# Layered recurrent attention on two sequences, gated by routed experts

A Trainium2 kernel in raw Bass, and a series of changes to it. Each change is traced through the code, then its result is given.

A first block loads the tokens, normalises them, transposes them into `res`, splits that state into `res_h` and `res_l`, and computes the routing weights `cwT`. The second block walks the experts in pairs: PE forms two up projections per 512-token chunk in alternating `a_ps` and `c_ps` banks, Scalar applies Silu, Vector multiplies and weights, and PE accumulates the down projection in `y`, with counting semaphores between the engines. The third block runs one stage per layer and sequence and a closing one; each stage but the first and the last does the attention of one sequence while it finishes the residual, norm and feed-forward work of the other. There `state_l` counts rewritten states, and `z_ready`, `exp_done`, `phi_done` and `wo_done` pass tiles between PE, Scalar and Vector. A last block multiplies `res` by `gate`, transposes back, adds `x` and stores.

## The inputs

The reference program's inputs, by name, type and shape:

~~~text
L0_attn_x: float32 [2, 1024, 128]
L0_attn_Wq: float32 [8, 16, 128, 64]
L0_attn_bq: float32 [8, 16, 64]
L0_attn_Wk: float32 [8, 16, 128, 64]
L0_attn_bk: float32 [8, 16, 64]
L0_attn_Wv: float32 [8, 16, 128, 64]
L0_attn_bv: float32 [8, 16, 64]
L0_attn_Wo: float32 [8, 1024, 128]
L0_attn_bo: float32 [8, 128]
L0_attn_ln1_s: float32 [8, 128]
L0_attn_ln1_b: float32 [8, 128]
L0_attn_W1: float32 [8, 128, 512]
L0_attn_b1: float32 [8, 512]
L0_attn_W2: float32 [8, 512, 128]
L0_attn_b2: float32 [8, 128]
L0_attn_ln2_s: float32 [8, 128]
L0_attn_ln2_b: float32 [8, 128]
L0_ffn_gw: float32 [128, 32]
L0_ffn_gb: float32 [32]
L0_ffn_w1: float32 [32, 128, 64]
L0_ffn_b1: float32 [32, 64]
L0_ffn_w3: float32 [32, 128, 64]
L0_ffn_b3: float32 [32, 64]
L0_ffn_w2: float32 [32, 64, 128]
L0_ffn_b2: float32 [32, 128]
L0_ffn_sw1: float32 [128, 128]
L0_ffn_sb1: float32 [128]
L0_ffn_sw3: float32 [128, 128]
L0_ffn_sb3: float32 [128]
L0_ffn_sw2: float32 [128, 128]
L0_ffn_sb2: float32 [128]
~~~

## The kernel

This version passes the check below. Parts that the changes do not touch are left out, as marked.

~~~python
from contextlib import ExitStack
import numpy as np
import concourse.bass as bass
from concourse import mybir
ALU = mybir.AluOpType
ACT = mybir.ActivationFunctionType
AXX = mybir.AxisListType.X
F32 = mybir.dt.float32
F32R = mybir.dt.float32r
P = 128
LN_EPS = 1e-6
Z_EPS = 1e-6
IN_EPS = 1e-5
TINY = 1e-38
EXP_LN = "natural_log_exp_and_others"
def at_least(engine, semaphore, value):
    if isinstance(value, int) and value <= 0:
        return
    engine.wait_ge(semaphore, value)
def over(ap, axis, shape):
    return ap.unsqueeze(axis).broadcast_to(shape)
def recurrent_attention_gated_by_experts(nc: bass.Bass, t: dict, out: bass.AP):
    x_in = t["L0_attn_x"]
    SEQS, S, D = x_in.shape
    LAYERS, HEADS, _, HK = t["L0_attn_Wq"].shape
    FF = t["L0_attn_W1"].shape[2]
    EXPERTS, _, INTER = t["L0_ffn_w1"].shape
    T = SEQS * S
    TB = T // P
    CB = HEADS * HK // P
    FB = FF // P
    PAIRS = EXPERTS // 2
    N = 512
    CHUNKS = T // N
    GROUPS, PER_GROUP, TOP_GROUPS, TOP = 8, EXPERTS // 8, 4, 4
    STAGES = SEQS * LAYERS
    assert D == P and SEQS == 2 and S == 2 * N and 2 * INTER == P and CB == 8 and FB == 4
    x_tokens = x_in.rearrange("n s d -> (n s) d").rearrange("(b p) d -> p b d", p=P)
    out_tokens = out.rearrange("n s d -> (n s) d").rearrange("(b p) d -> p b d", p=P)
    weights_by_pair = nc.dram_tensor("expert_weights", [EXPERTS, T], F32, kind="Internal").ap()
    with ExitStack() as whole:
        def sb(name, shape, dtype=F32, ctx=whole):
            return ctx.enter_context(nc.sbuf_tensor(name, shape, dtype))
        def sem(name, ctx=whole):
            return ctx.enter_context(nc.semaphore(name))
# ... lines 46 to 50 left out
        x = sb("x", [P, TB, P])
        res = sb("res", [P, SEQS, S])
        res_h = sb("res_h", [P, SEQS, S], F32R)
        res_l = sb("res_l", [P, SEQS, S], F32R)
        gate = sb("gate", [P, T])
        rows_qk = sb("rows_qk", [P, P])
        rows_v1 = sb("rows_v1", [P, P])
        rows_misc = sb("rows_misc", [P, P])
        NF, NG = 5 * CB, FB + 6
        table_f = sb("table_f", [P, LAYERS, 5, CB])
        table_g = sb("table_g", [P, LAYERS, NG])
        moe_b13 = sb("moe_b13", [P, PAIRS + 1, 2])
        moe_sb2 = sb("moe_sb2", [P, 1])
        cwT = sb("cwT", [EXPERTS, T])
        with ExitStack() as c:
# ... lines 66 to 93 left out
            ps = [c.enter_context(nc.psum_tensor(f"ps{k}", [P, N], F32)) for k in range(8)]
# ... lines 95 to 102 left out
            ROWS = []
# ... lines 104 to 121 left out
            MISC = r
            mark = {}
            @block.vector
            def _(v):
                n = [0]
                def done(ins, name=None):
                    ins.then_inc(dve, 1)
                    n[0] += 1
                    if name:
                        mark[name] = n[0]
                    v.wait_ge(dve, n[0])
                def tt(o, a, b, op, name=None):
                    done(v.tensor_tensor(o, a, b, op), name)
                def ts(o, a, s1, s2, op0, op1=ALU.bypass, name=None):
                    done(v.tensor_scalar(o, a, s1, s2, op0, op1), name)
# ... lines 137 to 162 left out
                at += LAYERS * FB
                done(v.tensor_copy(moe_b13[:, 0:PAIRS, 0], rows[:, at:at + PAIRS]))
                at += PAIRS
                done(v.tensor_copy(moe_b13[:, 0:PAIRS, 1], rows[:, at:at + PAIRS]))
                at += PAIRS
                done(v.tensor_copy(table_g[:, :, 0:6], rows[:, at:at + 6 * LAYERS].rearrange("p (k l) -> p l k", l=LAYERS)))
                at += 6 * LAYERS
                done(v.tensor_copy(moe_b13[:, PAIRS, :], rows[:, at:at + 2]))
                done(v.tensor_copy(moe_sb2[:, :], rows[:, at + 2:at + 3]))
                for q in range(CHUNKS):
                    s, h = q // 2, q % 2 * N
                    v.wait_ge(turned, 2 + q)
                    done(v.tensor_copy(res[:, s, h:h + N], ps[1 + q][:, :]), f"state{q}")
                for s in range(SEQS):
                    done(v.tensor_copy(res_h[:, s, :], res[:, s, :]))
                    tt(res_l[:, s, :], res[:, s, :], res_h[:, s, :].bitcast(F32), ALU.subtract)
# ... lines 179 to 182 left out
                tt(lg[:, :, :], logits, over(gb[:, :], 1, per), ALU.add)
                done(v.tensor_reduce(col[:, :], lg[:, :, :], AXX, ALU.max))
                tt(lg[:, :, :], lg[:, :, :], over(col[:, :], 2, per), ALU.subtract, name="logits")
                v.wait_ge(exp_ready, 1)
# ... lines 187 to 189 left out
                fours = prob[:, :, :].rearrange("p b (g k) -> p (b g) k", k=PER_GROUP)
                tt(hi2[:, :, :], fours[:, :, 0:2], fours[:, :, 2:4], ALU.max)
                tt(lo2[:, :, :], fours[:, :, 0:2], fours[:, :, 2:4], ALU.min)
                tt(first[:, :], hi2[:, :, 0], hi2[:, :, 1], ALU.max)
                tt(second[:, :], hi2[:, :, 0], hi2[:, :, 1], ALU.min)
                tt(lo2[:, :, 0], lo2[:, :, 0], lo2[:, :, 1], ALU.max)
                tt(second[:, :], second[:, :], lo2[:, :, 0], ALU.max)
                tt(score[:, :, :].rearrange("p b g -> p (b g)"), first[:, :], second[:, :], ALU.add)
                by = [P, TB, GROUPS, GROUPS]
# ... lines 199 to 210 left out
                for b in range(TB):
                    done(v.max(best[:, b, :], masked[:, b, :]))
                least = best[:, :, TOP - 1:TOP].broadcast_to(per)
                real = slice(EXPERTS, 2 * EXPERTS)
# ... lines 215 to 229 left out
            def _(sp):
                for q in range(4):
                    sp.dma_start(x[:, 4 * q:4 * q + 4, :], x_tokens[:, 4 * q:4 * q + 4, :]).then_inc(x_in_sem, 16)
                sp.dma_start(gw[:, :], t["L0_ffn_gw"]).then_inc(gate_in, 16)
                sp.dma_start(gb[:, :], t["L0_ffn_gb"].rearrange("(a e) -> a e", a=1).broadcast_to([P, EXPERTS]))\
                    .then_inc(gate_in, 16)
                sp.wait_ge(columns_ready, CHUNKS)
                sp.dma_start(weights_by_pair, cwT[:, :]).then_inc(stored, 16)
                sp.wait_ge(stored, 16)
            @block.gpsimd
            def _(pool):
                pool.memset(ident[:, :], 0.0).then_inc(consts, 1)
                pool.memset(average[:, :], 1.0 / P).then_inc(consts, 1)
                pool.memset(ones[:, :], 1.0).then_inc(consts, 1)
                pool.memset(ln_eps[:, :], LN_EPS).then_inc(consts, 1)
                pool.memset(earlier[:, :, :], 1.0).then_inc(consts, 1)
                pool.memset(rows_misc[:, :], 0.0).then_inc(consts, 1)
                for k in range(2):
                    pool.memset(tie[k][:, :, :], 0.0).then_inc(consts, 1)
                pool.wait_ge(consts, 8)
                pool.affine_select(out=ident[:, :], in_=ident[:, :], compare_op=ALU.not_equal, fill=1.0, base=0,
                                   pattern=[[-1, P]], channel_multiplier=1).then_inc(consts, 1)
                pool.affine_select(out=earlier[:, :, :], in_=earlier[:, :, :], compare_op=ALU.is_gt, fill=0.0,
                                   base=0, pattern=[[1, GROUPS], [-1, GROUPS]], channel_multiplier=0)\
                    .then_inc(consts, 1)
            @block.scalar
            def _(sc):
                sc.wait_ge(consts, 8)
                for tile, row, ap in ROWS:
                    sc.dma_start(tile[row:row + ap.shape[0], :], ap).then_inc(rows_in, 16)
                sc.wait_ge(dve, mark["var"])
                sc.activation(root[:, :], var[:, :], ACT.Sqrt).then_inc(root_ready, 1)
                sc.wait_ge(dve, mark["logits"])
                sc.activation(prob[:, :, :], lg[:, :, :], ACT.Exp).then_inc(exp_ready, 1)
                for q in range(CHUNKS):
                    sc.wait_ge(turned, 3 + CHUNKS + q)
                    sc.activation(cwT[:, q * N:(q + 1) * N], ps[q if q else 6][0:EXPERTS, :], ACT.Copy)\
                        .then_inc(columns_ready, 1)
            @block.tensor
            def _(pe):
                pe.wait_ge(consts, 9)
                pe.wait_ge(rows_in, 16 * len(ROWS))
                pe.transpose(ps[0][:, 0:P], rows_qk[:, :], ident[:, :])
                pe.transpose(ps[0][:, P:2 * P], rows_v1[:, :], ident[:, :])
                pe.transpose(ps[0][:, 2 * P:3 * P], rows_misc[:, :], ident[:, :]).then_inc(turned, 1)
                pe.wait_ge(dve, mark["normed"])
                for q in range(CHUNKS):
                    for b in range(4):
                        ins = pe.transpose(ps[1 + q][:, b * P:(b + 1) * P], xc[:, 4 * q + b, :], ident[:, :])
                    ins.then_inc(turned, 1)
                pe.wait_ge(gate_in, 32)
                pe.wait_ge(dve, mark[f"state{CHUNKS - 1}"])
                for b in range(TB):
                    ins = pe.matmul(ps[5][:, b * EXPERTS:(b + 1) * EXPERTS],
                                    res[:, b // 8, (b % 8) * P:(b % 8 + 1) * P], gw[:, :], start=True, stop=True)
                ins.then_inc(turned, 1)
                pe.wait_ge(dve, mark["weights"])
                for q in range(CHUNKS):
                    for b in range(4):
                        ins = pe.transpose(ps[q if q else 6][0:EXPERTS, b * P:(b + 1) * P], cw[:, 4 * q + b, :],
                                           ident[:, :])
                    ins.then_inc(turned, 1)
        with ExitStack() as c:
# ... lines 293 to 302 left out
            y = [c.enter_context(nc.psum_tensor(f"y{q}", [P, N], F32)) for q in range(CHUNKS)]
            a_ps = [c.enter_context(nc.psum_tensor(f"a_ps{k}", [P, N], F32)) for k in range(2)]
            c_ps = [c.enter_context(nc.psum_tensor(f"c_ps{k}", [P, N], F32)) for k in range(2)]
# ... lines 306 to 312 left out
            silu_ready = sem("silu_ready", c)
            prod_ready = sem("product_ready", c)
            hid_ready = sem("hidden_ready", c)
            down_done = sem("hidden_used", c)
            gate_ready = sem("gate_ready", c)
            block = c.enter_context(nc.Block())
            LOOPS = PAIRS // 2
            w1d, w3d, w2d = (t[f"L0_ffn_{n}"] for n in ("w1", "w3", "w2"))
            @block.sync
            def _(sp):
                def load(pair, k, used):
                    at_least(sp, split_ready, used[0])
                    for m, w in enumerate((w1d, w3d)):
                        sp.dma_start(raw[k][:, m, :].rearrange("d (e k) -> d e k", e=2),
                                     w[bass.ds(2 * pair, 2), :, :].rearrange("e d k -> d e k")).then_inc(raw_in[k], 16)
                    at_least(sp, down_done, used[1])
                    sp.dma_start(w2[k][:, :], w2d[bass.ds(2 * pair, 2), :, :].rearrange("e k d -> (e k) d"))\
                        .then_inc(w2_in[k], 16)
                    at_least(sp, hid_ready, used[1])
                    for e in range(2):
                        sp.dma_start(share[k][e * INTER:(e + 1) * INTER, :],
                                     weights_by_pair[bass.ds(2 * pair + e, 1), :].broadcast_to([INTER, T]))\
                            .then_inc(share_in[k], 16)
                sp.dma_start(b2[:, :], t["L0_ffn_b2"]).then_inc(b2_in, 16)
                load(0, 0, (0, 0))
                load(1, 1, (0, 0))
                with sp.Fori(0, LOOPS - 1) as i:
                    load(2 * i + 2, 0, (2 * i + 1, 8 * i + 4))
                    load(2 * i + 3, 1, (2 * i + 2, 8 * i + 8))
                sp.wait_ge(split_ready, PAIRS - 1)
                sp.dma_start(raw[0][:, 0, :], t["L0_ffn_sw1"]).then_inc(raw_in[0], 16)
                sp.dma_start(raw[0][:, 1, :], t["L0_ffn_sw3"]).then_inc(raw_in[0], 16)
                sp.wait_ge(down_done, 4 * PAIRS - 4)
                sp.dma_start(w2[0][:, :], t["L0_ffn_sw2"]).then_inc(w2_in[0], 16)
            @block.tensor
            def _(pe):
                def up(k, q, n, w_first):
                    if q == 0:
                        pe.wait_ge(split_ready, w_first)
                    s, h = q // 2, slice(q % 2 * N, q % 2 * N + N)
                    for m, bank in enumerate((a_ps[q % 2], c_ps[q % 2])):
                        pe.matmul(bank[:, :], w13_h[k][:, m, :], res_h[:, s, h], start=True, stop=False)
                        pe.matmul(bank[:, :], w13_h[k][:, m, :], res_l[:, s, h], start=False, stop=False)
                        ins = pe.matmul(bank[:, :], w13_l[k][:, m, :], res_h[:, s, h], start=False, stop=True)
                    ins.then_inc(up_ready, 1)
                def down(k, q, n, loads, last=False):
                    if q == 0:
                        pe.wait_ge(w2_in[k], 16 * loads)
                    pe.wait_ge(prod_ready if last else hid_ready, n + 1)
                    pe.matmul(y[q][:, :], w2[k][:, :], hid[q % 2][:, :], start=False, stop=last).then_inc(down_done, 1)
                pe.wait_ge(b2_in, 16)
                for q in range(CHUNKS):
                    pe.matmul(y[q][:, :], b2[:, :], cwT[:, q * N:(q + 1) * N], start=True, stop=False)
                up(0, 0, 0, 1)
                with pe.Fori(0, LOOPS) as i:
                    for m in range(8):
                        k1, q1 = (m + 1) // 4 % 2, (m + 1) % 4
                        up(k1, q1, 8 * i + m + 1, 2 * i + 1 + (m + 1) // 4)
                        down(m // 4, m % 4, 8 * i + m, i + 1)
                for q in range(CHUNKS):
                    if q < 3:
                        up(0, q + 1, 4 * PAIRS + q + 1, PAIRS + 1)
                    down(0, q, 4 * PAIRS + q, LOOPS + 1, last=True)
            @block.scalar
            def _(sc):
                def silu(k, q, n, pair):
                    if q == 0:
                        sc.wait_ge(split_ready, pair + 1)
                    sc.wait_ge(up_ready, n + 1)
                    sc.activation(act_a[q % 2][:, :], a_ps[q % 2][:, :], ACT.Silu,
                                  bias=b13[k][:, 0:1]).then_inc(silu_ready, 1)
                with sc.Fori(0, LOOPS) as i:
                    for m in range(8):
                        silu(m // 4, m % 4, 8 * i + m, 2 * i + m // 4)
                for q in range(CHUNKS):
                    silu(0, q, 4 * PAIRS + q, PAIRS)
                for q in range(CHUNKS):
                    if q == 0:
                        sc.wait_ge(down_done, 4 * PAIRS + CHUNKS)
                    sc.activation(gate[:, q * N:(q + 1) * N], y[q][:, :], ACT.Silu, bias=moe_sb2[:, 0:1])\
                        .then_inc(gate_ready, 1)
            @block.vector
            def _(v):
                def split(k, pair, loads):
                    v.wait_ge(raw_in[k], 32 * loads)
                    at_least(v, up_ready, 4 * (pair - 1))
                    v.tensor_scalar(b13[k][:, :], moe_b13[:, bass.ds(pair, 1), :].rearrange("p l k -> p (l k)"), 0.0, None,
                                    ALU.add).then_inc(bias_placed, 1)
                    v.wait_ge(bias_placed, pair + 1)
                    v.tensor_copy(w13_h[k][:, :, :], raw[k][:, :, :]).then_inc(upper_ready, 1)
                    v.wait_ge(upper_ready, pair + 1)
                    v.tensor_tensor(w13_l[k][:, :, :], raw[k][:, :, :], w13_h[k][:, :, :].bitcast(F32),
                                    ALU.subtract).then_inc(split_ready, 1)
                def product(q, n, k, loads, shared=False):
                    v.wait_ge(silu_ready, n + 1)
                    o = hid[q % 2] if shared else prod[q % 2]
                    v.scalar_tensor_tensor(out=o[:, :], in0=c_ps[q % 2][:, :], scalar=b13[k][:, 1:2],
                                           in1=act_a[q % 2][:, :], op0=ALU.add, op1=ALU.mult)\
                        .then_inc(prod_ready, 1)
                    if shared:
                        return
                    v.wait_ge(prod_ready, n + 1)
                    if q == 0:
                        v.wait_ge(share_in[k], 32 * loads)
                    v.tensor_tensor(hid[q % 2][:, :], o[:, :], share[k][:, q * N:(q + 1) * N], ALU.mult)\
                        .then_inc(hid_ready, 1)
                split(0, 0, 1)
                with v.Fori(0, LOOPS) as i:
                    for m in range(8):
                        if m == 0:
                            split(1, 2 * i + 1, i + 1)
                        product(m % 4, 8 * i + m, m // 4, i + 1)
                        if m == 5:
                            split(0, 2 * i + 2, i + 2)
                for q in range(CHUNKS):
                    product(q, 4 * PAIRS + q, 0, 0, shared=True)
        with ExitStack() as c:
            raw = [sb(f"qkv_raw{g}", [P, 3, S // 2], F32, c) for g in range(2)]
            wh = [sb(f"qkv_h{g}", [P, 3, S // 2], F32R, c) for g in range(2)]
            wl = [sb(f"qkv_l{g}", [P, 3, S // 2], F32R, c) for g in range(2)]
            wo = [sb(f"wo{g}", [P, 4, P], F32, c) for g in range(2)]
            wg = [sb(f"wo_scaled{s}", [P, CB, P], F32, c) for s in range(SEQS)]
            w1 = sb("ff1", [P, FF], F32, c)
            w2 = sb("ff2", [P, FB, P], F32, c)
            par_f = [sb(f"par_f{s}", [P, 5, CB], F32, c) for s in range(SEQS)]
            par_g = [sb(f"par_g{s}", [P, NG], F32, c) for s in range(SEQS)]
            ek, eq = sb("exp_k", [P, S], F32, c), sb("exp_q", [P, S], F32, c)
            phi_k = sb("phi_k", [P, S], F32, c)
            phi_q = [sb(f"phi_q{k}", [P, S], F32, c) for k in range(2)]
            lnq = sb("ln_q", [P, S], F32, c)
            miss = [sb(f"miss{k}", [P, S], F32, c) for k in range(2)]
            sum_k = [sb(f"sum_k{k}", [P, 1], F32, c) for k in range(2)]
            sum_kv = [sb(f"sum_kv{k}", [P, 1], F32, c) for k in range(2)]
            scale = [sb(f"scale{k}", [P, 1], F32, c) for k in range(2)]
            inv = [sb(f"inv{k}", [P, 1], F32, c) for k in range(2)]
            mean_v = [sb(f"mean_v{k}", [P, 1], F32, c) for k in range(2)]
            bias_y = sb("bias_y", [P, 1], F32, c)
            g_act = sb("g_act", [P, S], F32, c)
            r_sum = sb("r_sum", [P, S], F32, c)
            centred = sb("centred", [P, S], F32, c)
            square = sb("square", [P, S], F32, c)
# ... lines 454 to 456 left out
            z = [c.enter_context(nc.psum_tensor(f"z{k}", [P, S], F32)) for k in range(2)]
            yp = c.enter_context(nc.psum_tensor("yp", [P, S], F32))
            gp = c.enter_context(nc.psum_tensor("gp", [P, S], F32))
# ... lines 460 to 477 left out
            centred_ready, copied, squared, var_ready = (sem(n, c) for n in (
                "centred_ready", "centred_copied", "squared", "variance_ready"))
            ln_var, rstd_ready, normed = sem("ln_variance", c), sem("rstd_ready", c), sem("normed", c)
            state_ready = sem("state_ready", c)
            state_h, state_l = sem("state_upper_ready", c), sem("state_split", c)
            up_ready, hid_ready = sem("ff_up_ready", c), sem("ff_hidden_ready", c)
            down_ready, gelu_down = sem("ff_down_ready", c), sem("gelu_down_ready", c)
            block = c.enter_context(nc.Block())
            LOOPS = LAYERS - 1
            BO, B2, S1, _, S2, _, FF1 = range(7)
            @block.sync
            def _(sp):
                wq, wk, wv, wod = (t[f"L0_attn_{n}"] for n in ("Wq", "Wk", "Wv", "Wo"))
                def qkv(layer, g):
                    for m, w in enumerate((wk, wv, wq)):
                        heads = w[bass.ds(layer, 1), g * HEADS // 2:(g + 1) * HEADS // 2, :, :]
                        sp.dma_start(raw[g][:, m, :].rearrange("d (h k) -> d h k", k=HK),
                                     heads.rearrange("l h d k -> d (l h) k")).then_inc(raw_in[g], 16)
                def output(layer, g):
                    rows = wod[bass.ds(layer, 1), g * 4 * P:(g + 1) * 4 * P, :]
                    sp.dma_start(wo[g][:, :, :], rows.rearrange("l (c p) d -> p (l c) d", p=P)).then_inc(wo_in[g], 16)
                def ff(layer):
                    sp.dma_start(w1[:, :], t["L0_attn_W1"][bass.ds(layer, 1), :, :].rearrange("l d f -> (l d) f"))\
                        .then_inc(ff_in, 16)
                    sp.dma_start(w2[:, :, :], t["L0_attn_W2"][bass.ds(layer, 1), :, :]
                                 .rearrange("l (c p) d -> p (l c) d", p=P)).then_inc(ff_in, 16)
                for g in range(2):
                    qkv(0, g)
                for g in range(2):
                    output(0, g)
                ff(0)
                with sp.Fori(0, LOOPS) as i:
                    for g in range(2):
                        sp.wait_ge(w_split[g], 3 * (i + 1))
                        qkv(i + 1, g)
                    for g in range(2):
                        sp.wait_ge(wg_ready, 16 * i + 12 + 4 * g)
                        output(i + 1, g)
                    sp.wait_ge(down_ready, 2 * i + 2)
                    ff(i + 1)
            @block.tensor
            def _(pe):
                def project(s, u, j, m):
                    n = 3 * u + m
                    at_least(pe, *((kv_done, u), (phi_done, 2 * u), (phi_done, 2 * u + 1))[m])
                    zt, g = z[(3 * j + m) % 2], j // 4
                    cols = slice(j % 4 * P, j % 4 * P + P)
                    h, l = wh[g][:, m, cols], wl[g][:, m, cols]
                    for k in range(2):
                        at = slice(k * N, (k + 1) * N)
                        pe.matmul(zt[:, at], h, res_h[:, s, at], start=True, stop=False)
                        pe.matmul(zt[:, at], h, res_l[:, s, at], start=False, stop=False)
                        ins = pe.matmul(zt[:, at], l, res_h[:, s, at], start=False, stop=True)
                    ins.then_inc(z_ready, 1)
                def output(s, u, j):
                    pe.wait_ge(miss_ready, u + 1)
                    pe.wait_ge(wg_ready, u + 1)
                    for k in range(2):
                        at = slice(k * N, (k + 1) * N)
                        ins = pe.matmul(yp[:, at], wg[s][:, j, :], miss[j % 2][:, at], start=(j == 0),
                                        stop=(j == CB - 1))
                    ins.then_inc(wo_done, 1)
                def across(matrix, operand, ready):
                    for k in range(2):
                        at = slice(k * N, (k + 1) * N)
                        ins = pe.matmul(gp[:, at], matrix[:, :], operand[:, at], start=True, stop=True)
                    ins.then_inc(ready, 1)
                def up(n, k):
                    b, half = k // 2, k % 2
                    if k < 2:
                        pe.wait_ge(ln_var, 2 * n - 1)
                    else:
                        pe.wait_ge(hid_ready, 8 * (n - 1) + k - 1)
                    at = slice(half * N, (half + 1) * N)
                    pe.matmul(gp[:, at], w1[:, b * P:(b + 1) * P], mid[:, at], start=True, stop=True)\
                        .then_inc(up_ready, 1)
                def stage(n, s, layer=0, following=None, attention=True, rest=True):
                    for j in range(CB):
                        u = 8 * n + j
                        if attention:
                            if s == 0 and j % 4 == 0:
                                pe.wait_ge(w_split[j // 4], 3 * (layer_of(n) + 1))
                            if j == 0:
                                pe.wait_ge(state_l, n + 1)
                            project(s, u, j, 0)
                        if rest and j == 3:
                            pe.wait_ge(squared, 2 * n - 1)
                            pe.wait_ge(copied, 2 * n - 1)
                            across(average, square, var_ready)
                        if rest and j == 4:
                            pe.wait_ge(ff_in, 32 * (layer + 1))
                            pe.wait_ge(state_ready, 2 * n - 1)
                            for k in range(4):
                                up(n, k)
                        if rest and j == 7:
                            pe.wait_ge(squared, 2 * n)
                            pe.wait_ge(copied, 2 * n)
                            across(average, square, var_ready)
                        if attention:
                            project(s, u, j, 1)
                        if rest and j == 2:
                            pe.wait_ge(sum_ready, 2 * n - 1)
                            across(centre, r_sum, centred_ready)
                        if rest and j == 5:
                            pe.wait_ge(hid_ready, 8 * n)
                            for k in range(2):
                                at = slice(k * N, (k + 1) * N)
                                for b in range(FB):
                                    ins = pe.matmul(gp[:, at], w2[:, b, :], hid[:, b, at], start=(b == 0),
                                                    stop=(b == FB - 1))
                            ins.then_inc(down_ready, 1)
                        if rest and j == 6:
                            pe.wait_ge(sum_ready, 2 * n)
                            across(centre, r_sum, centred_ready)
                        if attention:
                            project(s, u, j, 2)
                        if j < 2 and rest:
                            output(1 - s, u - 2, CB - 2 + j)
                        elif j >= 2 and attention:
                            if j == 2:
                                at_least(pe, gelu_y, n)
                            output(s, u - 2, j - 2)
                        if rest and j == 1:
                            for b in range(CB):
                                ins = pe.matmul(gp[:, 0:1], wg[1 - s][:, b, :], ones[:, 0:1], start=(b == 0),
                                                stop=(b == CB - 1))
                            ins.then_inc(const_ready, 1)
                        if rest and j == 4:
                            for k in range(4, 8):
                                up(n, k)
                def layer_of(n):
                    return 0 if isinstance(n, int) else here[0]
                here = [None]
                stage(0, 0, rest=False)
                with pe.Fori(0, LOOPS) as i:
                    here[0] = i + 1
                    stage(2 * i + 1, 1, i)
                    stage(2 * i + 2, 0, i)
                stage(STAGES - 1, 1, LAYERS - 1)
                stage(STAGES, 0, LAYERS - 1, attention=False)
            @block.scalar
            def _(sc):
                def exponent(s, u, j, m, out_tile, read_by):
                    sc.wait_ge(z_ready, 3 * u + m + 1)
                    if j == 0 and m == 0:
                        sc.wait_ge(par_f_ready, stage_count[0] + 1)
                    at_least(sc, phi_done, read_by)
                    sc.activation(out_tile[:, :], z[(3 * j + m) % 2][:, :], ACT.Exp,
                                  bias=par_f[s][:, 1 if m == 0 else 0, j:j + 1]).then_inc(exp_done, 1)
                def logarithm(u, j):
                    sc.wait_ge(scale_ready, u + 1)
                    sc.wait_ge(phi_q_ready, u + 1)
                    at_least(sc, miss_ready, u)
                    sc.activation(lnq[:, :], phi_q[j % 2][:, :], ACT.Ln, scale=scale[j % 2][:, 0:1], bias=1.0)\
                        .then_inc(ln_done, 1)
                def negated(u, j):
                    sc.wait_ge(ln_done, u + 1)
                    at_least(sc, wo_done, u - 1)
                    sc.activation(miss[j % 2][:, :], lnq[:, :], ACT.Exp, scale=-1.0).then_inc(miss_ready, 1)
                def gelu_hidden(n, s, k):
# ... lines 638 to 642 left out
                def norm_rstd(count):
                    sc.wait_ge(var_ready, count)
                    sc.activation(rstd[:, :], gp[:, :], ACT.Ln, bias=ln_eps[:, 0:1]).then_inc(ln_var, 1)
                    sc.wait_ge(ln_var, count)
                    sc.activation(rstd[:, :], rstd[:, :], ACT.Exp, scale=-0.5).then_inc(rstd_ready, 1)
                def copy_centred(count):
                    sc.wait_ge(centred_ready, count)
                    sc.activation(centred[:, :], gp[:, :], ACT.Copy).then_inc(copied, 1)
                stage_count = [0]
                def stage(n, s, attention=True, rest=True):
                    stage_count[0] = n
                    for j in range(CB):
# ... lines 655 to 690 left out
                sc.preload_act_table_set(EXP_LN)
                stage(0, 0, rest=False)
                with sc.Fori(0, LOOPS) as i:
                    stage(2 * i + 1, 1)
                    stage(2 * i + 2, 0)
                stage(STAGES - 1, 1)
                stage(STAGES, 0, attention=False)
            @block.vector
            def _(v):
                def split(g, m, layer):
                    v.wait_ge(raw_in[g], 48 * (layer + 1))
                    v.tensor_copy(wh[g][:, m, :], raw[g][:, m, :]).then_inc(w_upper[g], 1)
                    v.wait_ge(w_upper[g], 3 * layer + m + 1)
                    v.tensor_tensor(wl[g][:, m, :], raw[g][:, m, :], wh[g][:, m, :].bitcast(F32),
                                    ALU.subtract).then_inc(w_split[g], 1)
                def feature_map(u, j, m, e, s, o, total):
                    q = 0 if m == 0 else 1
                    v.wait_ge(exp_done, 2 * u + q + 1)
                    v.tensor_scalar(e[:, :], e[:, :], 1.0, -1.0 if q else 0.0, ALU.min, ALU.add).then_inc(capped, 1)
                    v.wait_ge(capped, 2 * u + q + 1)
                    v.scalar_tensor_tensor(out=o[:, :], in0=z[(3 * j + m) % 2][:, :],
                                           scalar=par_f[s][:, 3 if m == 0 else 0, j:j + 1], in1=e[:, :],
                                           op0=ALU.add, op1=ALU.max, accum_out=total).then_inc(phi_done, 1)
                def add_one(u, o):
                    v.wait_ge(phi_done, 2 * u + 2)
                    v.tensor_scalar(o[:, :], o[:, :], 1.0, None, ALU.add).then_inc(phi_q_ready, 1)
                def add_residual(a, b, ready, count, to):
                    v.wait_ge(ready, to)
                    v.tensor_tensor(r_sum[:, :], a, b, ALU.add).then_inc(sum_ready, 1)
                def square_centred(count):
                    v.wait_ge(copied, count)
                    v.tensor_tensor(square[:, :], centred[:, :], centred[:, :], ALU.mult).then_inc(squared, 1)
# ... lines 723 to 729 left out
                def scale_output(s, u, j):
                    v.wait_ge(mean_v_ready, u + 1)
                    v.tensor_scalar(wg[s][:, j, :], wo[j // 4][:, j % 4, :], mean_v[j % 2][:, 0:1], None,
                                    ALU.mult).then_inc(wg_ready, 1)
                def stage(n, s, layer=0, following=None, attention=True, rest=True):
                    p = 1 - s
                    for j in range(CB):
# ... lines 737 to 746 left out
                                v.wait_ge(wo_in[j // 4], 16 * (following + 1))
                            scale_output(s, u - 1, j - 1)
                        if rest and j == 2:
                            v.wait_ge(const_ready, n)
                            v.wait_ge(par_g_ready, n)
                            v.tensor_scalar(bias_y[:, :], gp[:, 0:1], par_g[p][:, BO:BO + 1], None, ALU.add)\
                                .then_inc(bias_ready, 1)
                        if attention:
                            v.wait_ge(z_ready, 3 * u + 2)
                            v.wait_ge(phi_done, 2 * u + 1)
                            v.tensor_tensor_reduce(phi_k[:, :], phi_k[:, :], z[(3 * j + 1) % 2][:, :], 1.0, 0.0,
                                                   ALU.mult, ALU.add, sum_kv[k][:, 0:1]).then_inc(kv_done, 1)
                            at_least(v, ln_done, u - 1)
                            v.tensor_scalar(scale[k][:, :], sum_k[k][:, :], 1.0 / Z_EPS, None, ALU.mult)\
                                .then_inc(scale_ready, 1)
                            v.tensor_scalar(inv[k][:, :], sum_k[k][:, :], TINY, None, ALU.max).then_inc(guarded, 1)
                        if rest and j == 2:
                            add_residual(g_act[:, :], res[:, p, :], gelu_y, 2 * n - 1, n)
                        if rest and j == 6:
                            add_residual(g_act[:, :], mid[:, :], gelu_down, 2 * n, n)
                        if attention:
                            v.wait_ge(guarded, u + 1)
                            v.reciprocal(inv[k][:, :], inv[k][:, :]).then_inc(inv_ready, 1)
                            at_least(v, ln_done, u - 1)
                            feature_map(u, j, 2, eq, s, phi_q[k], None)
                            add_one(u, phi_q[k])
                            v.wait_ge(inv_ready, u + 1)
                            v.wait_ge(kv_done, u + 1)
                            v.scalar_tensor_tensor(out=mean_v[k][:, :], in0=sum_kv[k][:, :], scalar=inv[k][:, 0:1],
                                                   in1=par_f[s][:, 4, j:j + 1], op0=ALU.mult, op1=ALU.add)\
                                .then_inc(mean_v_ready, 1)
                        if rest and j == 2:
                            square_centred(2 * n - 1)
                        if rest and j == 3:
                            finish_norm(2 * n - 1, p, S1, mid[:, :])
                        if rest and j == 6:
                            square_centred(2 * n)
                        if rest and j == 7:
                            finish_norm(2 * n, p, S2, res[:, p, :])
                            v.wait_ge(state_ready, 2 * n)
                            v.tensor_copy(res_h[:, p, :], res[:, p, :]).then_inc(state_h, 1)
                            v.wait_ge(state_h, n)
                            v.tensor_tensor(res_l[:, p, :], res[:, p, :], res_h[:, p, :].bitcast(F32), ALU.subtract)\
                                .then_inc(state_l, 1)
                        if attention and j == 4 and following is not None:
                            v.tensor_copy(par_f[p][:, :, :], table_f[:, bass.ds(following, 1), :, :]
                                          .rearrange("p l k c -> p (l k) c")).then_inc(par_f_ready, 1)
                        if attention and s == 1 and 4 <= j < 7 and following is not None:
                            if j == 4:
                                v.wait_ge(z_ready, 3 * u)
                            split(0, j - 4, following)
                        if attention and s == 0 and j < 3:
                            split(1, j, following)
                v.sem_inc(state_l, SEQS)
                v.tensor_copy(par_f[0][:, :, :], table_f[:, 0, :, :]).then_inc(par_f_ready, 1)
                for m in range(3):
                    split(0, m, 0)
                stage(0, 0, following=0, rest=False)
                with v.Fori(0, LOOPS) as i:
                    stage(2 * i + 1, 1, i, i + 1)
                    stage(2 * i + 2, 0, i, i + 1)
                stage(STAGES - 1, 1, LAYERS - 1)
                stage(STAGES, 0, LAYERS - 1, attention=False)
        with ExitStack() as c:
            prod = sb("gated", [P, T], F32, c)
            back = [c.enter_context(nc.psum_tensor(f"back{q}", [P, N], F32)) for q in range(CHUNKS)]
            gated, turned = sem("gated_ready", c), sem("turned_back", c)
            added, stored = sem("output_ready", c), sem("output_stored", c)
            block = c.enter_context(nc.Block())
            @block.vector
            def _(v):
                for q in range(CHUNKS):
                    at = slice(q * N, (q + 1) * N)
                    v.tensor_tensor(prod[:, at], res[:, q // 2, q % 2 * N:(q % 2 + 1) * N], gate[:, at], ALU.mult)\
                        .then_inc(gated, 1)
                for q in range(CHUNKS):
                    v.wait_ge(turned, q + 1)
                    v.tensor_tensor(x[:, 4 * q:4 * q + 4, :], x[:, 4 * q:4 * q + 4, :],
                                    back[q][:, :].rearrange("p (b d) -> p b d", d=P), ALU.add).then_inc(added, 1)
            @block.tensor
            def _(pe):
                for q in range(CHUNKS):
                    pe.wait_ge(gated, q + 1)
                    for b in range(4):
                        at = slice((4 * q + b) * P, (4 * q + b + 1) * P)
                        ins = pe.transpose(back[q][:, b * P:(b + 1) * P], prod[:, at], ident[:, :])
                    ins.then_inc(turned, 1)
            @block.sync
            def _(sp):
                for q in range(CHUNKS):
                    sp.wait_ge(added, q + 1)
                    sp.dma_start(out_tokens[:, 4 * q:4 * q + 4, :], x[:, 4 * q:4 * q + 4, :]).then_inc(stored, 16)
                sp.wait_ge(stored, 16 * CHUNKS)
INPUTS = ["L0_attn_x"] + [f"L0_attn_{n}" for n in (
# ... lines 841 to 843 left out
def kernel(**inputs):
    import concourse.bacc as bacc
    from concourse.bass_utils import run_bass_kernel_spmd
    nc = bacc.Bacc("TRN2", target_bir_lowering=False, num_devices=1)
    arrays, tensors = {}, {}
    for name in INPUTS:
        a = np.ascontiguousarray(inputs[name])
        arrays[f"in_{name}"] = a
        tensors[name] = nc.dram_tensor(f"in_{name}", a.shape, mybir.dt.from_np(a.dtype), kind="ExternalInput").ap()
    x = arrays["in_L0_attn_x"]
    out = nc.dram_tensor("out", x.shape, mybir.dt.from_np(x.dtype), kind="ExternalOutput").ap()
# ... lines 855 to 857 left out
~~~

## The check

Each version is built for the chip and then run in the instruction-level simulator with its race detector on. The run must end, and the outputs must be finite and agree with the reference within bounds. A version can fail by a data race (a PSUM bank conflict among them), a semaphore race, a deadlock, NaN or inf, wrong values, a read of memory that it has not written, or a refusal by the build. The simulator fills memory that was never written with NaN and refuses most reads of bytes that still belong to an earlier tile.

## Change 1, to the kernel above

~~~diff
--- before.py
+++ after.py
@@ -598,6 +598,7 @@
                                 at_least(pe, gelu_y, n)
                             output(s, u - 2, j - 2)
                         if rest and j == 1:
+                            at_least(pe, ln_var, 2 * n - 2)
                             for b in range(CB):
                                 ins = pe.matmul(gp[:, 0:1], wg[1 - s][:, b, :], ones[:, 0:1], start=(b == 0),
                                                 stop=(b == CB - 1))
@@ -797,7 +798,6 @@
                             split(0, j - 4, following)
                         if attention and s == 0 and j < 3:
                             split(1, j, following)
-                v.sem_inc(state_l, SEQS)
                 v.tensor_copy(par_f[0][:, :, :], table_f[:, 0, :, :]).then_inc(par_f_ready, 1)
                 for m in range(3):
                     split(0, m, 0)
~~~

The change makes the tensor engine wait on ln_var before the ones matmul into gp[:, 0:1], and deletes the vector engine's opening v.sem_inc(state_l, SEQS). Two things are to be checked: whether ln_var reaches 2 * n - 2 without depending on that matmul, and whether state_l can reach n + 1 before project first runs in each stage.

`norm_rstd` raises `ln_var` once per call, behind `sc.wait_ge(var_ready, count)`. PE issues `across(average, square, var_ready)` at `j == 3` and `j == 7` of every stage with `rest`, from stage 1 on. The `across` that brings `var_ready` to 2n - 2 is therefore at `j == 7` of stage n - 1, ahead of the ones matmul of stage n; for n = 1 the value is 0. The tensor work behind this count does not include that matmul.

With `v.sem_inc(state_l, SEQS)` gone, `state_l` starts at 0 and rises with the `tensor_tensor` into `res_l[:, p, :]` under `if rest and j == 7`. Vector's stage 0 has `rest=False`, so the first increment lies in stage 1. PE at n = 0 meets `pe.wait_ge(state_l, n + 1)`, a wait for 1, ahead of `project(s, u, j, 0)`.

PE holds, so `z_ready` stays 0. Scalar's `exponent` needs 1 there before it raises `exp_done`. Vector's stage 0 needs `v.wait_ge(z_ready, 3 * u + 2)`, which is 2. Vector never leaves stage 0, and the increment in stage 1 never comes: a deadlock.

Verdict: it deadlocks.

Result: the version deadlocked.

~~~text
DeadlockException: Deadlock detected!
simulate(): machine quiescent with 42 timeline(s) still parked — deadlock:
  core 0 I-2016: parked on SemWait { wait: SyncWait { sync_type: semaphore, id: 135, ant_name: Some("z_ready"), wait_mode: sem_ge_imm, wait_value: Some(1), wait_reg: None }, receive_overhead_ns: 4 }
  core 0 I-2837: parked on SemWait { wait: SyncWait { sync_type: semaphore, id: 137, ant_name: Some("exp_done"), wait_mode: sem_ge_imm, wait_value: Some(1), wait_reg: None }, receive_overhead_ns: 7 }
  core 0 I-2839: parked on DeviceAcquire { device: Engine { engine: DVE, component: WAIT_STAGE }, role: OTHER, parts: DeviceParts { mask: 65535, mode: 0 } }
  core 0 I-2841: parked on DeviceAcquire { device: Engine { engine: DVE, component: WAIT_STAGE }, role: OTHER, parts: DeviceParts { mask: 65535, mode: 0 } }
[cut]
~~~

## Change 2, to the kernel above

~~~diff
--- before.py
+++ after.py
@@ -349,6 +349,7 @@
                 def up(k, q, n, w_first):
                     if q == 0:
                         pe.wait_ge(split_ready, w_first)
+                    at_least(pe, prod_ready, n - 1)
                     s, h = q // 2, slice(q % 2 * N, q % 2 * N + N)
                     for m, bank in enumerate((a_ps[q % 2], c_ps[q % 2])):
                         pe.matmul(bank[:, :], w13_h[k][:, m, :], res_h[:, s, h], start=True, stop=False)
@@ -375,7 +376,7 @@
                     down(0, q, 4 * PAIRS + q, LOOPS + 1, last=True)
             @block.scalar
             def _(sc):
-                def silu(k, q, n, pair):
+                def silu(k, q, n, pair, free):
                     if q == 0:
                         sc.wait_ge(split_ready, pair + 1)
                     sc.wait_ge(up_ready, n + 1)
@@ -383,9 +384,9 @@
                                   bias=b13[k][:, 0:1]).then_inc(silu_ready, 1)
                 with sc.Fori(0, LOOPS) as i:
                     for m in range(8):
-                        silu(m // 4, m % 4, 8 * i + m, 2 * i + m // 4)
-                for q in range(CHUNKS):
-                    silu(0, q, 4 * PAIRS + q, PAIRS)
+                        silu(m // 4, m % 4, 8 * i + m, 2 * i + m // 4, 8 * i + max(m - 1, 0))
+                for q in range(CHUNKS):
+                    silu(0, q, 4 * PAIRS + q, PAIRS, 4 * PAIRS + q - 1)
                 for q in range(CHUNKS):
                     if q == 0:
                         sc.wait_ge(down_done, 4 * PAIRS + CHUNKS)
@@ -403,9 +404,10 @@
                     v.wait_ge(upper_ready, pair + 1)
                     v.tensor_tensor(w13_l[k][:, :, :], raw[k][:, :, :], w13_h[k][:, :, :].bitcast(F32),
                                     ALU.subtract).then_inc(split_ready, 1)
-                def product(q, n, k, loads, shared=False):
+                def product(q, n, k, loads, free, shared=False):
                     v.wait_ge(silu_ready, n + 1)
                     o = hid[q % 2] if shared else prod[q % 2]
+                    at_least(v, down_done, free)
                     v.scalar_tensor_tensor(out=o[:, :], in0=c_ps[q % 2][:, :], scalar=b13[k][:, 1:2],
                                            in1=act_a[q % 2][:, :], op0=ALU.add, op1=ALU.mult)\
                         .then_inc(prod_ready, 1)
@@ -421,11 +423,11 @@
                     for m in range(8):
                         if m == 0:
                             split(1, 2 * i + 1, i + 1)
-                        product(m % 4, 8 * i + m, m // 4, i + 1)
+                        product(m % 4, 8 * i + m, m // 4, i + 1, 8 * i + max(m - 1, 0))
                         if m == 5:
                             split(0, 2 * i + 2, i + 2)
                 for q in range(CHUNKS):
-                    product(q, 4 * PAIRS + q, 0, 0, shared=True)
+                    product(q, 4 * PAIRS + q, 0, 0, 4 * PAIRS + q - 1, shared=True)
         with ExitStack() as c:
             raw = [sb(f"qkv_raw{g}", [P, 3, S // 2], F32, c) for g in range(2)]
             wh = [sb(f"qkv_h{g}", [P, 3, S // 2], F32R, c) for g in range(2)]
@@ -558,7 +560,7 @@
                             if s == 0 and j % 4 == 0:
                                 pe.wait_ge(w_split[j // 4], 3 * (layer_of(n) + 1))
                             if j == 0:
-                                pe.wait_ge(state_l, n + 1)
+                                at_least(pe, state_l, n - 1)
                             project(s, u, j, 0)
                         if rest and j == 3:
                             pe.wait_ge(squared, 2 * n - 1)
@@ -598,6 +600,7 @@
                                 at_least(pe, gelu_y, n)
                             output(s, u - 2, j - 2)
                         if rest and j == 1:
+                            at_least(pe, ln_var, 2 * n - 2)
                             for b in range(CB):
                                 ins = pe.matmul(gp[:, 0:1], wg[1 - s][:, b, :], ones[:, 0:1], start=(b == 0),
                                                 stop=(b == CB - 1))
@@ -797,7 +800,6 @@
                             split(0, j - 4, following)
                         if attention and s == 0 and j < 3:
                             split(1, j, following)
-                v.sem_inc(state_l, SEQS)
                 v.tensor_copy(par_f[0][:, :, :], table_f[:, 0, :, :]).then_inc(par_f_ready, 1)
                 for m in range(3):
                     split(0, m, 0)
~~~

The change adds waits on prod_ready, down_done and ln_var, gives silu a free argument it does not use, and deletes v.sem_inc(state_l, SEQS) while lowering the state_l wait to n - 1. Two things are to be checked: whether state_l at n - 1 means res_h and res_l of sequence s are rewritten, and whether silu overwrites act_a only after product has read it.

`state_l` now starts at 0 and gains 1 per stage with `rest`, at `j == 7`, on the write of `res_l[:, p, :]` that follows `res_h[:, p, :]`. After stage n - 1 it stands at n - 1, and `p` there is the sequence `s` of stage n. Stage 0 passes -1, so `at_least` returns; stage 1 asks for 0 and reads the first block's split; stage 2 asks for 1, given by stage 1. The wait marks exactly the needed rewrite.

`silu` n writes `act_a[q % 2]`, last read by product n - 2. It waits for `up_ready` n + 1, raised by the last matmul of `up` n, and that matmul stands behind `at_least(pe, prod_ready, n - 1)`. Each product raises `prod_ready` once, so products 0 to n - 2 have read their buffers.

The new `down_done` value is n - 1, or n at `m == 0`. Down n - 1 needs `hid_ready` n, from product n - 1, already issued. The `ln_var` count 2n - 2 rests on the `across` of stage n - 1. `up` n asks for product n - 2, which needs silu n - 2 and downs that PE issues ahead of `up` n. No wait needs its own successor.

Verdict: it passes the check.

Result: the version passed the check.

## Change 3, on top of change 2

~~~diff
--- before.py
+++ after.py
@@ -380,6 +380,7 @@
                     if q == 0:
                         sc.wait_ge(split_ready, pair + 1)
                     sc.wait_ge(up_ready, n + 1)
+                    at_least(sc, prod_ready, free)
                     sc.activation(act_a[q % 2][:, :], a_ps[q % 2][:, :], ACT.Silu,
                                   bias=b13[k][:, 0:1]).then_inc(silu_ready, 1)
                 with sc.Fori(0, LOOPS) as i:
@@ -560,7 +561,7 @@
                             if s == 0 and j % 4 == 0:
                                 pe.wait_ge(w_split[j // 4], 3 * (layer_of(n) + 1))
                             if j == 0:
-                                at_least(pe, state_l, n - 1)
+                                pe.wait_ge(state_l, n + 1)
                             project(s, u, j, 0)
                         if rest and j == 3:
                             pe.wait_ge(squared, 2 * n - 1)
~~~

The change makes silu wait for prod_ready to reach free, and sets the tensor engine's state_l wait at the start of a stage to n + 1. Two things are to be checked: whether prod_ready reaches free without needing the silu that waits for it, and whether state_l, as incremented in this version, reaches n + 1 before each stage's first project.

In the loop `silu` n has n = 8i + m and `free` = 8i + max(m - 1, 0). For m from 1 to 7 that is n - 1, products 0 to n - 2; at m = 0 it is n, products 0 to n - 1. Product n - 1 needs `silu_ready` n, given by silu n - 1, and downs that PE issues before `up` n - 1. The shared pass asks for 4 * PAIRS + q - 1, again n - 1. The expert block runs through.

In the version it starts from, no opening `sem_inc` exists, so `state_l` begins at 0. Its increment sits on the `res_l[:, p, :]` write under `if rest and j == 7`, and Vector's `stage(0, 0, following=0, rest=False)` skips it. The first one belongs to stage 1.

PE's stage 0 now asks `pe.wait_ge(state_l, n + 1)`, value 1, before its first `project`. Without that, `z_ready` stays 0; `exponent` on Scalar waits for 1, and Vector waits for `exp_done` 1 and `z_ready` 2 in its stage 0. Vector cannot enter stage 1, where the missing increment is. The circle is closed and the kernel deadlocks.

Verdict: it deadlocks.

Result: the version deadlocked.

~~~text
DeadlockException: Deadlock detected!
simulate(): machine quiescent with 42 timeline(s) still parked — deadlock:
  core 0 I-2051: parked on SemWait { wait: SyncWait { sync_type: semaphore, id: 135, ant_name: Some("z_ready"), wait_mode: sem_ge_imm, wait_value: Some(1), wait_reg: None }, receive_overhead_ns: 4 }
  core 0 I-2872: parked on SemWait { wait: SyncWait { sync_type: semaphore, id: 137, ant_name: Some("exp_done"), wait_mode: sem_ge_imm, wait_value: Some(1), wait_reg: None }, receive_overhead_ns: 7 }
  core 0 I-2874: parked on DeviceAcquire { device: Engine { engine: DVE, component: WAIT_STAGE }, role: OTHER, parts: DeviceParts { mask: 65535, mode: 0 } }
  core 0 I-2876: parked on DeviceAcquire { device: Engine { engine: DVE, component: WAIT_STAGE }, role: OTHER, parts: DeviceParts { mask: 65535, mode: 0 } }
[cut]
~~~

## Change 4, on top of change 2

~~~diff
--- before.py
+++ after.py
@@ -380,6 +380,7 @@
                     if q == 0:
                         sc.wait_ge(split_ready, pair + 1)
                     sc.wait_ge(up_ready, n + 1)
+                    at_least(sc, prod_ready, free)
                     sc.activation(act_a[q % 2][:, :], a_ps[q % 2][:, :], ACT.Silu,
                                   bias=b13[k][:, 0:1]).then_inc(silu_ready, 1)
                 with sc.Fori(0, LOOPS) as i:
~~~

The change makes silu wait until prod_ready reaches its free argument before it writes act_a. Two things are to be checked: whether every product counted in free, including at m == 0, can finish without the silu that waits for it, and whether that count covers the last product that read the same act_a buffer, in the loop and in the shared pass.

`silu` n in the loop has n = 8i + m and `free` = 8i + max(m - 1, 0). At m = 0 that is n, so it waits for product n - 1. That product needs `silu_ready` n, raised by silu n - 1, earlier on Scalar. It has m = 7 and so also waits for `down_done` n - 2, the downs up to n - 3, which PE issues ahead of `up` n - 1. For n = 8: product 7 needs silu 7 and downs 0 to 5. For m from 1 to 7, `free` is n - 1 and the last counted product is n - 2, which needs silu n - 2. At i = 0 the first two values are 0. No counted product needs the waiting silu.

The chunk index has the parity of n, so `act_a[q % 2]` was last read by product n - 2, whose `scalar_tensor_tensor` carries the `prod_ready` increment. A count of n - 1 covers products 0 to n - 2, and n at m = 0 covers one more. The shared pass has n = 4 * PAIRS + q and `free` = 4 * PAIRS + q - 1, which is n - 1. The old contents are read before each overwrite.

Verdict: it passes the check.

Result: the version passed the check.

## Change 5, on top of change 4

~~~diff
--- before.py
+++ after.py
@@ -349,7 +349,6 @@
                 def up(k, q, n, w_first):
                     if q == 0:
                         pe.wait_ge(split_ready, w_first)
-                    at_least(pe, prod_ready, n - 1)
                     s, h = q // 2, slice(q % 2 * N, q % 2 * N + N)
                     for m, bank in enumerate((a_ps[q % 2], c_ps[q % 2])):
                         pe.matmul(bank[:, :], w13_h[k][:, m, :], res_h[:, s, h], start=True, stop=False)
~~~

The change removes the tensor engine's wait on prod_ready at the start of up in the expert block. Two things are to be checked: whether the remaining waits keep up from overwriting c_ps[q % 2] before the product two steps earlier has read it, and whether they keep it from overwriting a_ps[q % 2] before the matching silu has read it.

PE's program runs `up` n directly behind `down` n - 2: each loop step issues `up` for 8i + m + 1 and then `down` for 8i + m. In the loop that down stands behind `hid_ready` n - 1. Vector raises it on the `hid` multiply, which follows `v.wait_ge(prod_ready, n + 1)` with product n - 2's own index, so `prod_ready` was n - 1. That increment belongs to the `scalar_tensor_tensor` reading `c_ps[q % 2]`. In the shared pass, `up` 4 * PAIRS + 2 follows down 4 * PAIRS, which waits for `prod_ready` 4 * PAIRS + 1 itself. The Trainium skill, "TensorE: Matmul & The Clock Gate", says matmuls start in program order, so `up` cannot overtake the down's wait. The read of `c_ps` is finished; `up` 0 and 1 are the first uses of their banks.

`a_ps[q % 2]` was last read by silu n - 2, whose activation raises `silu_ready` to n - 1. Product n - 2 waits for exactly that count before it can raise `prod_ready` to n - 1. The chain that frees `c_ps` therefore has the Silu read inside it, and both banks are free when `up` n writes.

Verdict: it passes the check.

Result: the version passed the check.

## Change 6, to the kernel above

~~~diff
--- before.py
+++ after.py
@@ -349,6 +349,7 @@
                 def up(k, q, n, w_first):
                     if q == 0:
                         pe.wait_ge(split_ready, w_first)
+                    at_least(pe, prod_ready, n - 1)
                     s, h = q // 2, slice(q % 2 * N, q % 2 * N + N)
                     for m, bank in enumerate((a_ps[q % 2], c_ps[q % 2])):
                         pe.matmul(bank[:, :], w13_h[k][:, m, :], res_h[:, s, h], start=True, stop=False)
~~~

The change makes up in the expert block wait until prod_ready reaches n - 1 before its matmuls write a_ps and c_ps. Two things are to be checked: whether prod_ready can reach n - 1 without needing the up that waits or any later tensor instruction, and whether the counts passed as n match product's increments through the loop and the shared pass.

`down` n - 2 stands directly ahead of `up` n in PE's program, with `pe.wait_ge(prod_ready if last else hid_ready, n + 1)` on its own index: `hid_ready` n - 1 in the loop. Vector's `hid` multiply, which raises that, follows its wait for `prod_ready` n - 1. So `prod_ready` already holds n - 1 when PE reaches the new line. For `up` 9, down 7 has waited for `hid_ready` 8, and the new wait asks for 8. `up` 0 passes -1 and `at_least` returns; `up` 1 asks for 0. The wait needs nothing from its own `up` or from later tensor work.

Each `product` raises `prod_ready` once, on its `scalar_tensor_tensor`, shared or not, with indices 8i + m and then 4 * PAIRS + q. The loop gives 8 * LOOPS = 4 * PAIRS increments and the shared pass 4 more. `up` receives 0, then 8i + m + 1, ending at 4 * PAIRS, then 4 * PAIRS + 1 to + 3. The last asks for 4 * PAIRS + 2, and down 4 * PAIRS + 1 ahead of it waited for the same number. The counts agree throughout.

Verdict: it passes the check.

Result: the version passed the check.
